# A change to a kernel

A Trainium2 kernel in raw Bass. Each change is traced through the code before it is run; then its result is given, and at the end why.

## The inputs

From the reference program:

~~~python
kernel_name = 'mk_early_fusion_d2_tok_img256_r4_ecc6dc'
~~~

The reference program's inputs, by name, type and shape:

~~~text
x: float32 [8, 1, 1024, 64]
txt: float32 [8, 32, 64]
L0_tok_d_gamma_batched: float32 [1024, 1024]
L0_tok_Wq: float32 [64, 64]
L0_tok_bq: float32 [64]
L0_tok_Wk: float32 [64, 64]
L0_tok_bk: float32 [64]
L0_tok_Wv: float32 [64, 64]
L0_tok_bv: float32 [64]
L0_tok_Wo: float32 [64, 64]
L0_tok_bo: float32 [64]
L0_tok_prelu_a: float32 []
L0_attn_qkv_w: float32 [64, 192]
L0_attn_qkv_b: float32 [192]
L0_attn_proj_w: float32 [64, 64]
L0_attn_proj_b: float32 [64]
L0_attn_rpb_table: float32 [127, 8]
L0_ffn_gate_w: float32 [64, 16]
L0_ffn_gate_b: float32 [16]
L0_ffn_w1: float32 [16, 64, 128]
L0_ffn_b1: float32 [16, 128]
L0_ffn_w2: float32 [16, 128, 64]
L0_ffn_b2: float32 [16, 64]
L0_ffn_gamma: float32 [64]
L0_ffn_beta: float32 [64]
L1_attn_Wq: float32 [64, 64]
L1_attn_Wkv: float32 [128, 64]
L1_attn_Wproj: float32 [64, 64]
L1_attn_bproj: float32 [64]
L1_ffn_ln1_w: float32 [64]
L1_ffn_ln2_w: float32 [64]
L1_ffn_wq: float32 [64, 64]
L1_ffn_wk: float32 [32, 64]
L1_ffn_wv: float32 [32, 64]
L1_ffn_wo: float32 [64, 64]
L1_ffn_router_w: float32 [8, 64]
L1_ffn_w1: float32 [8, 170, 64]
L1_ffn_w2: float32 [8, 64, 170]
L1_ffn_w3: float32 [8, 170, 64]
~~~

## The kernel

This version passes the check below. Parts that the changes do not touch are left out, as marked.

~~~python
from contextlib import ExitStack
import numpy as np
import concourse.bass as bass
from concourse import mybir
F32 = mybir.dt.float32
BF16 = mybir.dt.bfloat16
U32 = mybir.dt.uint32
ALU = mybir.AluOpType
ACT = mybir.ActivationFunctionType
AX = mybir.AxisListType
P = 128
B = 8
TX = 1024
TT = 32
N = TX + TT
C = 64
NT = 9
FULL = 8
NPAD = NT * P
BANK = 512
TH = N // 3
# ... lines 22 to 24 left out
class Names:
    def __init__(self, nc, ctx, const, stage):
        self.nc, self.ctx, self.const, self.stage = nc, ctx, const, stage
        self.side = ("left", "right")[const["building"] % 2]
# ... lines 29 to 37 left out
def enter(eng, const, who):
# ... lines 39 to 48 left out
    if who == "pe":
        left = const["psum_left"].get(no - 1)
        if left is not None:
            left(eng)
# ... lines 53 to 57 left out
def tidy(pool, const):
# ... lines 59 to 66 left out
    for n in numbers:
        if runs and runs[-1].stop == n:
            runs[-1] = range(runs[-1].start, n + 1)
        else:
            runs.append(range(n, n + 1))
# ... lines 72 to 74 left out
def ahead(sp, const):
    no = const["no"]
    fetch = const["fetch"].pop(no + 1, None)
    if fetch is None:
# ... lines 79 to 86 left out
def first_loads(sp, const):
    fetch = const["fetch"].pop(const["no"], None)
    if fetch is not None:
        fetch(sp)
def early(eng, const, who, slot):
    no = const["no"]
    parts = const["early"].get((no + 1, who), {})
    if slot in parts:
# ... lines 95 to 100 left out
        parts.pop(slot)(eng)
def not_early(eng, const, who):
    for _, part in sorted(const["early"].pop((const["no"], who), {}).items(), key=lambda x: x[0]):
        part(eng)
# ... lines 105 to 116 left out
def at_least(eng, sem, value):
    if not isinstance(value, int) or value > 0:
        eng.wait_ge(sem, value)
def by_two(eng, step):
    step(0, 0, True, False)
    for it in range(0, (B - 2) // 2):
# ... lines 123 to 126 left out
    for it in range(0, (B - 2) // 2):
# ... lines 128 to 133 left out
def token_mix(nc, a, const, ps, h_out):
# ... lines 135 to 139 left out
    with ExitStack() as ctx:
# ... lines 141 to 212 left out
        def _(pe):
# ... lines 214 to 232 left out
            def values(b, par):
                pe.wait_ge(S["k_made"], b + 1)
                for m in range(nt // 2):
                    for r in range(2):
                        mm = pe.matmul(ps[:, SIDE + r, m * C:(m + 1) * C], xT[half(r), m * P:(m + 1) * P],
                                       wf[half(r), V0:V0 + C], start=True, stop=True)
                mm.then_inc(S["v_mm"], 1)
# ... lines 240 to 245 left out
            def scores(b, i, last):
                if i == nt:
                    if last:
                        return
                    b, i = b + 1, 0
                par, n = b % 2, b * nt + i
                if i == 0:
                    pe.wait_ge(S["q_made"], b + 1)
                    pe.wait_ge(S["k_made"], b + 1)
                at_least(pe, S["g_made"], n - 1)
                for r in range(2):
                    mm = pe.matmul(ps[:, 2 * (n % 2) + r, :], k[half(r), par, i % 2, (i // 2) * P:(i // 2 + 1) * P],
                                   q[half(r), par, :], start=True, stop=True)
                mm.then_inc(S["s_mm"], 1)
# ... lines 260 to 269 left out
            def step(b, par, first, last):
                for i in range(nt):
                    scores(b, i + 1, last)
                    if not last:
                        if i == place["k"]:
                            keys(b + 1, 1 - par)
                        if i == place["v"]:
                            values(b + 1, 1 - par)
                    weigh(b, i)
                    if not last:
                        if i == place["x_turn"]:
                            x_turn(b + 1, 1 - par)
                        if i == place["q"]:
                            queries(b + 1, 1 - par)
                    if not first and i == place["y_turn"]:
                        y_turn(b - 1, 1 - par)
# ... lines 286 to 306 left out
            values(0, 0)
# ... lines 308 to 311 left out
            scores(0, 0, False)
# ... lines 313 to 338 left out
            def step(b, par, first, last):
                if not first:
                    end(b - 1, 1 - par)
                if not last:
                    x_turned(b + 1)
                if not first:
                    end_rows(b - 1, 1 - par)
                if not last:
                    projected(b + 1, 1 - par)
# ... lines 348 to 364 left out
        def _(dve):
            enter(dve, const, "dve")
            def values(b, par):
                dve.wait_ge(S["v_mm"], b + 1)
                at_least(dve, S["pv_mm"], (b - 1) * nt)
                dve.tensor_tensor(v[:, par, :, :].rearrange("p (m r) c -> p r m c", r=2),
                                  ps[:, SIDE:SIDE + 2, 0:nt // 2 * C].rearrange("p r (m c) -> p r m c", c=C),
                                  bv[:, :].unsqueeze(1).unsqueeze(1).broadcast_to([P, 2, nt // 2, C]), ALU.add)\
                    .then_inc(S["v_made"], 1)
# ... lines 374 to 379 left out
            def step(b, par, first, last):
                for i in range(nt):
                    n = b * nt + i
                    dve.wait_ge(S["s_mm"], n + 1)
                    at_least(dve, S["pv_mm"], n - 1)
                    dve.tensor_tensor(g[:, 2 * (n % 2):2 * (n % 2) + 2, :], ps[:, 2 * (n % 2):2 * (n % 2) + 2, :],
                                      gamT[:, i, :].rearrange("p (r n) -> p r n", r=2), ALU.mult).then_inc(S["g_made"], 1)
                    if not first and i == place["activate"]:
                        activate(b - 1, 1 - par)
                if not last:
                    values(b + 1, 1 - par)
# ... lines 391 to 399 left out
            values(0, 0)
# ... lines 401 to 453 left out
        def parts(x, m, slot0, n, step=1):
# ... lines 455 to 727 left out
            def step(b, par):
                for m in range(NB):
                    if b > 0 and m < 4:
                        copy_queries(b - 1, m)
                    if b > 0 and m == 4:
                        copy_last(b - 1, 1 - par)
                    difference(b, par, m)
                if b == 0:
                    measure(dve, 2, 0)
                if b + 2 < B:
                    norm(dve, b + 2, par)
                for m in range(NB):
                    low(b, m)
                if b + 3 < B:
                    measure(dve, b + 3, 1 - par)
                if b in (4, 5, 6):
                    early(dve, const, "dve", b - 3)
# ... lines 745 to 753 left out
def attend_causal(nc, a, const, ps, qt_d, kt_d, v_d, vt_d, o_d):
    stage = "cau"
    U = 4
    PPB = kt_d.shape[1]
    pairs = B * PPB
# ... lines 759 to 762 left out
    RING, MRING, QT = 4, 3, 3
    groups = []
    for t in range(3):
        q0 = t * TH
        part = [(i, max(0, i * P - q0) if i >= 2 else 0) for i in range(FULL) if i * P < q0 + TH]
        groups += [(t, part[n:n + 2]) for n in range(0, len(part), 2)]
        if TX < q0 + TH:
            groups.append((t, [(None, max(0, TX - q0))]))
    NG, NU = len(groups), sum(len(g) for _, g in groups)
    first_unit = [sum(len(g) for _, g in groups[:n]) for n in range(NG)]
    group_of = [n for n, (_, g) in enumerate(groups) for _ in g]
    third_last = [max(n for n, (t, _) in enumerate(groups) if t == x) for x in range(3)]
# ... lines 775 to 781 left out
    side = ([("max", 1, m) for m in range(AHEAD, NM)] + [("max", 2, m) for m in range(BETWEEN)]
            + [("turn", 1, w) for w in range(QT)] + [("max", 2, m) for m in range(BETWEEN, AHEAD)])
    assert len(side) % MRING == 0
    cut = [len(side) * c // NU for c in range(NU + 1)]
    with ExitStack() as ctx:
# ... lines 787 to 799 left out
        (set_up, mpart_set, ms_set, mask_set, s_mm, p_made, pv_mm, o_cp, mx_mm, mx_red, m_row, m_hi, m_r1, m_mid, c_made,
         t_mm, t_cp) = nm.sems(
            "set_up", "mpart_set", "ms_set", "mask_set", "s_mm", "p_made", "pv_mm", "o_cp", "mx_mm", "mx_red", "m_row", "m_hi",
            "m_r1", "m_mid", "c_made", "t_mm", "t_cp")
# ... lines 804 to 806 left out
        IT = pairs // U
# ... lines 808 to 812 left out
        def body(eng, step):
            for it in range(0, IT - 1):
                step(it, False)
            step(IT - 1, True)
# ... lines 817 to 835 left out
        def _(sp):
# ... lines 837 to 840 left out
            for it in range(1, IT):
                for u in range(U):
                    sp.wait_ge(pv_mm, (it * U + u + 1 - U) * NG)
# ... lines 844 to 846 left out
        def _(pool):
# ... lines 848 to 856 left out
            def step(it):
                for u in range(U):
                    pool.wait_ge(o_cp, (it * U + u + 1) * 3)
                    for g in range(4):
                        s, par = g // 2, g % 2
                        bi, pp = pair_of(it, u)
                        r = (2 * pp + s) * DV
                        dst = o_d[bi, par, r:r + DV, :].rearrange("b p n -> (b p) n")
                        pool.dma_start(dst, o[32 * g:32 * g + DV, u % 2, :]).then_inc(stored[u % 2], 16)
# ... lines 866 to 868 left out
        def _(pe):
# ... lines 870 to 872 left out
            def ring_free(pos, k, last):
                kind, ahead, n = side[pos - MRING]
                pair = k + ahead - (pos < MRING)
                if kind == "turn":
                    pe.wait_ge(t_cp, pair * QT + n + 1)
                elif last:
                    pe.wait_ge(mx_red, min(pair * NM + n + 1, pairs * NM))
                else:
                    pe.wait_ge(mx_red, pair * NM + n + 1)
            def max_scores(m, u, slot):
# ... lines 883 to 885 left out
                if s is not None:
# ... lines 887 to 899 left out
            def turn(w, slot):
                bank = ps[:, 4 + slot, :].bitcast(BF16)
                if w == QT - 1:
# ... lines 903 to 907 left out
            def side_step(it, u, pos, last):
# ... lines 909 to 917 left out
                if kind == "max":
                    max_scores(n, slot, pos % MRING)
                else:
                    turn(n, pos % MRING)
            pe.wait_ge(loads[0], NL)
            for m in range(AHEAD):
                if m >= MRING:
                    pe.wait_ge(mx_red, m - MRING + 1)
                max_scores(m, 0, m % MRING)
            for pos in range(len(side)):
                side_step(-1, U - 1, pos, False)
            def scores(it, u, g, last):
                t, parts = groups[g]
                for c, (i, off) in enumerate(parts):
# ... lines 932 to 935 left out
                    tile = FULL if i is None else i
# ... lines 937 to 939 left out
                    for s in range(2):
                        at, r0 = (bank, TT * s) if i is None else (bank + s, 0)
# ... lines 942 to 949 left out
            def values(it, u, g):
                t, parts = groups[g]
                n0 = u * NU + first_unit[g]
                if g == 0 or third_last[t - 1] == g - 1:
                    pe.wait_ge(o_cp, (it * U + u) * 3 + t)
                of_third = [x for tt, part in groups if tt == t for x, _ in part]
                for c, (i, off) in enumerate(parts):
                    pe.wait_ge(p_made, it * U * NU + n0 + c + 1)
                    r = (n0 + c) % RING
                    for s in range(2):
                        cg = 2 * s + (0 if i is None else i % 2)
                        mine = [x for x in of_third if (0 if x is None else x % 2) == cg % 2]
                        if i is None:
                            mm = pe.matmul(ps[32 * cg:32 * cg + 32, 7, off:TH], vt[:, u, s, :], p[0:2 * TT, r, 0, off:TH],
                                           start=mine[0] == i, stop=mine[-1] == i)
                        else:
                            mm = pe.matmul(ps[32 * cg:32 * cg + 32, 7, off:TH], v[:, u, i, s, :], p[:, r, s, off:TH],
                                           start=mine[0] == i, stop=mine[-1] == i)
                mm.then_inc(pv_mm, 1)
            def step(it, last):
                for u in range(U):
                    for g in range(NG):
                        if u == 0 and g == 0:
                            pe.wait_ge(t_cp, (it * U + 1) * QT)
                            scores(it, 0, 0, last)
                        if g + 1 < NG:
                            scores(it, u, g + 1, last)
                        elif u + 1 < U:
                            pe.wait_ge(t_cp, (it * U + u + 2) * QT)
                            scores(it, u + 1, 0, last)
                        values(it, u, g)
            body(pe, step)
        @block.scalar
        def _(act):
            enter(act, const, "act")
            def turned(k, u, w):
                bank = ps[:, 4 + side.index(("turn", 1, w)) % MRING, :].bitcast(BF16)
                act.wait_ge(t_mm, k * QT + w + 1)
                if w == QT - 1:
# ... lines 989 to 992 left out
                cp.then_inc(t_cp, 1)
            def step(it, last):
                def out_third(u, t):
                    act.wait_ge(pv_mm, (it * U + u) * NG + third_last[t] + 1)
                    if t == 0:
                        act.wait_ge(stored[u % 2], (it * (U // 2) + u // 2) * 64)
                    act.activation(o[:, u % 2, t * TH:(t + 1) * TH], ps[:, 7, 0:TH], ACT.Identity).then_inc(o_cp, 1)
                pending = None
                for u in range(U):
                    for g, (t, parts) in enumerate(groups):
                        for c, (i, off) in enumerate(parts):
                            n = u * NU + first_unit[g] + c
                            act.wait_ge(s_mm, it * U * NU + n + 1)
                            if n >= RING:
                                old = n - RING
                                act.wait_ge(pv_mm, it * U * NG + (old // NU) * NG + group_of[old % NU] + 1)
                            else:
                                act.wait_ge(pv_mm, it * U * NG)
                            bank = 2 * (n % 2)
                            if i is None:
# ... lines 1013 to 1016 left out
                            if not (last and u == U - 1):
                                for w in range(QT):
                                    if cut[n % NU] <= side.index(("turn", 1, w)) < cut[n % NU + 1]:
                                        turned(it * U + u + 1, (u + 1) % U, w)
                        if pending is not None:
                            out_third(*pending)
                            pending = None
                        if g == third_last[t]:
                            pending = (u, t)
                out_third(*pending)
            for w in range(QT):
                turned(0, 0, w)
            body(act, step)
        @block.vector
        def _(dve):
# ... lines 1032 to 1034 left out
            dve.wait_ge(ms_set, 1)
            dve.wait_ge(mpart_set, 1)
            def make(k, u):
                for m, (s, j, i, k0, w) in enumerate(maxes):
                    place = (m - AHEAD if m >= AHEAD else side.index(("max", 2, m))) % MRING
                    dve.wait_ge(mx_mm, k * NM + m + 1)
                    if s is None:
                        red = dve.tensor_reduce(mpart[0:2 * TT, j, 0, i:i + 1], ps[0:2 * TT, 4 + place, 0:w], AX.X, ALU.max)
                    else:
                        red = dve.tensor_reduce(mpart[:, j, s, i:i + 1], ps[:, 4 + place, 0:w], AX.X, ALU.max)
                    red.then_inc(mx_red, 1)
                dve.wait_ge(mx_red, (k + 1) * NM)
                dve.tensor_reduce(mrow[:, :, :], mpart[:, :, :, :], AX.X, ALU.max).then_inc(m_row, 1)
                dve.wait_ge(m_row, k + 1)
                at_least(dve, t_mm, k * QT)
                dve.tensor_scalar(ms_rows(RM), mrow[:, :, :], -1.0, None, ALU.mult).then_inc(m_hi, 1)
                dve.wait_ge(m_hi, k + 1)
                dve.scalar_tensor_tensor(mrest[:, :, :], mrow[:, :, :], -1.0, ms_rows(RM), ALU.mult, ALU.subtract)\
                    .then_inc(m_r1, 1)
                dve.wait_ge(m_r1, k + 1)
                dve.tensor_copy(ms_rows(RM + 1), mrest[:, :, :]).then_inc(m_mid, 1)
                dve.wait_ge(m_mid, k + 1)
                dve.tensor_tensor(ms_rows(RM + 2), mrest[:, :, :], ms_rows(RM + 1), ALU.subtract).then_inc(c_made, 1)
            def step(it, last):
                for u in range(U - 1 if last else U):
                    make(it * U + u + 1, (u + 1) % U)
            make(0, 0)
            body(dve, step)
        yield ready
def attend_heads(nc, a, const, ps, qt_d, kt_d, v_d, vt_d, o_d, corner):
    stage = "att"
    U, PPB = 4, 4
    pairs = B * PPB
# ... lines 1068 to 1080 stand in the diff
    NM = len(maxes)
    AHEAD, BETWEEN = 9, 3
    side = ([("max", 1, m) for m in range(AHEAD, NM)] + [("max", 2, m) for m in range(BETWEEN)]
            + [("turn", 1, w) for w in range(QT)] + [("max", 2, m) for m in range(BETWEEN, AHEAD)])
    assert len(side) % MRING == 0
    place = [(m - AHEAD if m >= AHEAD else side.index(("max", 2, m))) % MRING for m in range(NM)]
    sides = (2, 1, 2, 1, 1, 2, 1, 1, 2) * 2 + (2, 1, 1, 3, 1, 1, 1, 1, 2)
    cut = [sum(sides[:c]) for c in range(NU + 1)]
    assert cut[NU] == len(side) and side[cut[9] - 1][2] == 21 and side[cut[18] - 1][2] == 34
    with ExitStack() as ctx:
        nm = Names(nc, ctx, const, stage)
        qT = nm.sb("qT", [P, U, N], BF16)
        mz = nm.sb("mz", [P, 2, NT, P], BF16)
        kT = nm.sb("kT", [P, U, N], BF16)
        kz = nm.sb("kz", [P, U, 2 * TT], BF16)
        qz = nm.sb("qz", [P, U, 2 * TT], BF16)
        v = nm.sb("v", [P, U, NT, 2, DV])
        vt = nm.sb("vt", [P, U, 2, DV])
        p = nm.sb("p", [P, PRING, 2, TH])
        o = nm.sb("o", [P, 2, N])
        mpart = nm.sb("mpart", [P, NT, 2, 3])
        mrow = nm.sb("mrow", [P, NT, 2])
        mrest = nm.sb("mrest", [P, NT, 2])
        t126 = nm.sb("t126", [P, 8])
        cor = nm.sb("cor", [P, 8, 3, 160], BF16)
        craw = nm.sb("craw", [P, 160, 8])
        cdel = nm.sb("cdel", [P, 3, 160 * 8])
        (set_up, blank, mz_set, mrow_set, t_in, cor_rest, cor_hi, s_mm, p_made, pv_mm, o_cp, mx_mm, mx_red, m_row, m_hi, m_r1, m_mid,
         c_made, t_mm, t_cp) = nm.sems(
            "set_up", "blank", "mz_set", "mrow_set", "t_in", "cor_rest", "cor_hi", "s_mm", "p_made", "pv_mm", "o_cp", "mx_mm", "mx_red", "m_row",
            "m_hi", "m_r1", "m_mid", "c_made", "t_mm", "t_cp")
        stored = nm.pool_dma(const, 2)
        loads = nm.sems("load0", "load1", "load2", "load3")
# ... lines 1114 to 1117 left out
        def body(eng, step):
            for it in range(0, IT - 1):
                step(it, False)
            step(IT - 1, True)
# ... lines 1122 to 1146 left out
        def corner_part(x):
            def part(dve):
# ... lines 1149 to 1151 left out
                    dve.tensor_tensor(cdel[:, 0, :].rearrange("p (m h) -> p m h", h=8), craw[:, :, :],
                                      t126[:, :].unsqueeze(1).broadcast_to([P, 160, 8]), ALU.subtract).then_inc(cor_rest, 1)
                else:
                    dve.wait_ge(cor_hi, x)
                    dve.tensor_tensor(cdel[:, x, :].rearrange("p (m h) -> p h m", h=8),
                                      cdel[:, x - 1, :].rearrange("p (m h) -> p h m", h=8), cor[:, :, x - 1, :],
                                      ALU.subtract).then_inc(cor_rest, 1)
                dve.wait_ge(cor_rest, x + 1)
                dve.tensor_copy(cor[:, :, x, :], cdel[:, x, :].rearrange("p (m h) -> p h m", h=8)).then_inc(cor_hi, 1)
            return part
        const["early"][const["building"], "dve"] = {x + 1: corner_part(x) for x in range(3)}
        yield fetch
        @block.sync
        def _(sp):
            enter(sp, const, "sp")
            first_loads(sp, const)
            sp.wait_ge(set_up, 2)
            for u in range(U):
                if u >= 2:
                    load(sp, 0, u)
                load_last(sp, 0, u)
            for it in range(1, IT):
                for u in range(U):
                    sp.wait_ge(pv_mm, (it * U + u + 1 - U) * NG)
                    load(sp, it, u)
                    load_last(sp, it, u)
            ahead(sp, const)
        @block.gpsimd
        def _(pool):
            enter(pool, const, "pool")
            pool.memset(kz[:, :, :], 0.0).then_inc(set_up, 1)
            pool.memset(qz[:, :, :], 0.0).then_inc(set_up, 1)
            pool.memset(mz[:, :, :, :], 0.0).then_inc(mz_set, 1)
# ... lines 1185 to 1192 stand in the diff
                    pool.wait_ge(o_cp, (it * U + u + 1) * 3)
                    for g in range(4):
                        s, par = g // 2, g % 2
                        r = (2 * u + s) * DV
                        dst = o_d[bass.ds(it, 1), par, r:r + DV, :].rearrange("b p n -> (b p) n")
                        pool.dma_start(dst, o[32 * g:32 * g + DV, u % 2, :]).then_inc(stored[u % 2], 16)
            for it in range(0, IT):
                step(it)
        @block.tensor
        def _(pe):
            enter(pe, const, "pe")
            pe.wait_ge(cor_hi, 3)
            eye = const["eye16"]
            def ring_free(pos, k, last):
                kind, ahead, n = side[pos - MRING]
                pair = k + ahead - (pos < MRING)
                if kind == "turn":
                    pe.wait_ge(t_cp, pair * QT + n + 1)
                elif last:
                    pe.wait_ge(mx_red, min(pair * NM + n + 1, pairs * NM))
                else:
                    pe.wait_ge(mx_red, pair * NM + n + 1)
                apart(pe, const)
            def max_scores(m, u):
                kind, s, j, c = maxes[m]
                bank = 4 + place[m]
                if kind == "full":
                    near = j == 0 and c == 1
                    mm = pe.matmul(ps[:, bank, :], qT[half(s), u, j * P:(j + 1) * P], kT[half(s), u, c * BANK:(c + 1) * BANK],
                                   start=True, stop=not near)
                    if near:
                        for x in range(3):
                            mm = pe.matmul(ps[:, bank, 384:512], eye[:, :], cor[:, 2 * u + s, x, 0:P], start=False, stop=x == 2)
                elif kind == "keys":
# ... lines 1227 to 1235 left out
            def turn(w, u, pos):
                u = u % 2
                bank = ps[:, 4 + pos % MRING, :].bitcast(BF16)
# ... lines 1239 to 1261 left out
                    pe.wait_ge(mx_red, m)
                max_scores(m, 0)
            for pos in range(len(side)):
                side_step(-1, U - 1, pos, False)
            def scores(it, u, g, last):
                t, parts = groups[g]
                cols = slice(t * TH, (t + 1) * TH)
                for c, (_, i) in enumerate(parts):
                    unit = first_unit[g] + c
                    n = (it * U + u) * NU + unit
                    if i is None:
                        for pos in range(cut[unit], cut[unit + 1]):
                            side_step(it, u, pos, last)
                    at_least(pe, p_made, n - 1)
                    apart(pe, const)
                    bank = 2 * (n % 2)
                    near = t == 0 and i in (FULL - 1, None)
                    if i is None:
                        mm = pe.matmul(ps[0:2 * TT, bank, 0:TH], kz[:, u, :], qT[:, u, cols], start=True, stop=not near)
                    else:
                        for s in range(2):
                            mm = pe.matmul(ps[:, bank + s, 0:TH], kT[half(s), u, i * P:(i + 1) * P], qT[half(s), u, cols],
                                           start=True, stop=not near)
                    if near:
                        for s in range(2):
                            for x in range(3):
                                out = ps[s * TT:(s + 1) * TT, bank, 0:P] if i is None else ps[:, bank + s, 0:P]
                                w = cor[:, 2 * u + s, x, P:160] if i is None else cor[:, 2 * u + s, x, 0:P]
                                mm = pe.matmul(out, w, eye[:, :], start=False, stop=x == 2)
                    mm.then_inc(s_mm, 1)
                    if i is not None:
                        for pos in range(cut[unit], cut[unit + 1]):
                            side_step(it, u, pos, last)
# ... lines 1295 to 1307 stand in the diff
                                           stop=True)
                        else:
                            cg = 2 * s + i % 2
# ... lines 1311 to 1329 stand in the diff
            def out_third(it, u, t):
                act.wait_ge(pv_mm, (it * U + u) * NG + third_last[t] + 1)
                if t == 0:
                    at_least(act, stored[u % 2], (it * (U // 2) + u // 2) * 64)
                act.activation(o[:, u % 2, t * TH:(t + 1) * TH], ps[:, 7, 0:TH], ACT.Identity).then_inc(o_cp, 1)
            def step(it, pending):
                for u in range(U):
                    for g, (t, parts) in enumerate(groups):
                        for c, (_, i) in enumerate(parts):
                            n = (it * U + u) * NU + first_unit[g] + c
                            act.wait_ge(s_mm, n + 1)
                            old = n - PRING
                            if old >= 0:
                                act.wait_ge(pv_mm, (old // NU) * NG + group_of[old % NU] + 1)
                            bank = 2 * (n % 2)
                            if i is None:
                                e = act.activation(p[0:2 * TT, n % PRING, 0, :], ps[0:2 * TT, bank, 0:TH], ACT.Exp)
# ... lines 1347 to 1362 stand in the diff
            not_early(dve, const, "dve")
            dve.wait_ge(mrow_set, 1)
            dve.wait_ge(mz_set, 1)
            def turned(k):
                u = k % U
                for w in range(QT):
                    bank = ps[:, 4 + side.index(("turn", 1, w)) % MRING, :].bitcast(BF16)
                    dve.wait_ge(t_mm, k * QT + w + 1)
                    if w == 0:
                        add = dve.tensor_tensor(qT[:, u, 0:TX], qT[:, u, 0:TX], bank[:, :], ALU.add)
                    else:
                        for s in range(2):
                            add = dve.tensor_tensor(qT[half(s), u, TX:N], qT[half(s), u, TX:N],
                                                    bank[half(s), s * TT:(s + 1) * TT], ALU.add)
                    add.then_inc(t_cp, 1)
            def make(k):
                def ms_rows(x):
                    return mz[:, k % 2, :, :].rearrange("p t (s r) -> p t s r", r=C)[:, :, :, x]
                for m, (kind, s, j, c) in enumerate(maxes):
                    if m == BETWEEN and k > 0:
                        turned(k - 1)
                    dve.wait_ge(mx_mm, k * NM + m + 1)
                    bank = 4 + place[m]
                    if kind == "full":
                        red = dve.tensor_reduce(mpart[:, j, s, c:c + 1], ps[:, bank, :], AX.X, ALU.max)
                    elif kind == "keys":
                        red = dve.tensor_reduce(mpart[:, 0:FULL, s, 2],
                                                ps[:, bank, 0:FULL * TT].rearrange("p (t n) -> p t n", n=TT), AX.X, ALU.max)
                    else:
                        red = dve.tensor_reduce(mpart[0:2 * TT, FULL, 0, c:c + 1], ps[0:2 * TT, bank, 0:TH], AX.X, ALU.max)
                    red.then_inc(mx_red, 1)
                dve.wait_ge(mx_red, (k + 1) * NM)
                dve.tensor_reduce(mrow[:, 0:FULL, :], mpart[:, 0:FULL, :, :], AX.X, ALU.max).then_inc(m_row, 1)
# ... lines 1396 to 1406 left out
            def step(it, last):
                for u in range(U - 1 if last else U):
                    make(it * U + u + 1)
            make(0)
            body(dve, step)
            turned(IT * U - 1)
        yield ready
def project(nc, a, const, ps, stage, heads, D, o_d, w_in_d, bias_d, res_d, h_out, least=None):
# ... lines 1415 to 1418 left out
    with ExitStack() as ctx:
# ... lines 1420 to 1427 left out
        bias = nm.sb("bias", [P, C]) if bias_d is not None else None
# ... lines 1429 to 1461 left out
        def fetch(sp):
# ... lines 1463 to 1465 left out
            if bias_d is not None:
# ... lines 1467 to 1493 left out
        def _(pool):
# ... lines 1495 to 1512 left out
            if bias_d is not None:
                pool.wait_ge(S["w_in"], 48)
            for b in range(B):
                if NO == 2 and b + 1 < B:
                    add_parts(b + 1, (b + 1) % 2)
                if bias_d is not None:
# ... lines 1519 to 1521 left out
        def _(pe):
# ... lines 1523 to 1554 left out
            pe.wait_ge(S["w_in"], 16 * (2 if bias_d is None else 3))
# ... lines 1556 to 1577 left out
        def _(dve):
            enter(dve, const, "dve")
            def front(b, par):
# ... lines 1581 to 1585 left out
                if least is not None:
# ... lines 1587 to 1590 left out
                for i, (t0, t1) in enumerate(SPAN):
                    if least is not None:
# ... lines 1593 to 1600 left out
            def back(b, par):
                if bias_d is not None:
# ... lines 1603 to 1629 left out
def moe(nc, a, const, ps, stage, relu, E, h_in, outer, h_out, gate_w, gate_b, norm_w, w1_d, b1_d, w3_d, w2_d, b2_d,
# ... lines 1631 to 1636 left out
    U = 2
    RING = 2
# ... lines 1639 to 1647 left out
    with ExitStack() as ctx:
# ... lines 1649 to 1699 left out
        names = ("blank", "w_in", "gate_in", "vec_in", "rows_in", "e_in", "iota_set", "sel_made",
                 "b2_hi", "b2_rest", "st_made", "agg_made", "var_made", "half_set", "rstd_made", "cen_made", "xn_made",
                 "t_mm", "t_cp", "lg_mm", "lg_made", "max_made", "gap_made",
# ... lines 1703 to 1718 left out
        def beside(k, par, first, last, n, end_parts, route_parts):
            for name, part in end_parts:
                if place[name] == n and not first:
                    part(k - 1, 1 - par)
            for name, part in route_parts:
                if place[name] == n and not last:
                    part(k + 1, 1 - par)
# ... lines 1726 to 1790 left out
        def first_stats(dve):
            for _, part in norm_parts[:-1]:
                part(dve, 0, 0)
        const["early"][const["building"], "dve"] = {1: first_stats, 2: lambda dve: norm(dve, 0, 0)}
        def left(pe):
            pe.wait_ge(S["add_made"], MK)
        const["psum_left"][const["building"]] = left
        yield fetch
        @block.sync
        def _(sp):
            enter(sp, const, "sp")
            first_loads(sp, const)
            sp.wait_ge(S["blank"], 3 if relu else 2)
# ... lines 1804 to 1825 left out
            def step(k, par, first, last):
                if not last and not (isinstance(k, int) and k == MK - 2):
                    sp.wait_ge(S["xn_made"], k + 1)
                    load(sp, k + 2, par)
                if k == MK - 1:
                    ahead(sp, const)
                end_rows(k)
                if not first:
                    store(k - 1)
# ... lines 1835 to 1839 left out
        def _(pool):
            enter(pool, const, "pool")
            pool.memset(gw[:, :, :], 0.0).then_inc(S["blank"], 1)
            if relu:
                pool.memset(b2[:, 0, :, :], 0.0).then_inc(S["blank"], 1)
            pool.memset(stk[:, :, :], 0.0).then_inc(S["blank"], 1)
# ... lines 1846 to 1848 left out
            pool.wait_ge(S["blank"], 3 if relu else 2)
# ... lines 1850 to 1871 left out
            def step(k, par, first, last):
                for n in range(NH):
                    beside(k, par, first, last, n, end_parts, route_parts)
                    if last and n == 7:
                        early(pool, const, "pool", 1)
# ... lines 1877 to 1883 left out
            for _, part in end_parts:
                part(MK - 1, (MK - 1) % 2)
# ... lines 1886 to 1888 left out
        def _(pe):
# ... lines 1890 to 1898 left out
            def logits(j, par):
                pe.wait_ge(S["t_cp"], j + 1)
# ... lines 1901 to 1930 left out
            def up1(at):
                k, par, n = at
                if n == 0:
                    pe.wait_ge(S["t_cp"], k + 1)
# ... lines 1935 to 1970 left out
            def step(k, par, first, last):
                for n in range(NH):
                    two, one = over(k, par, n + 2, last), over(k, par, n + 1, last)
                    if two:
                        up1(two)
                    if one:
                        spread(one)
                        if not relu:
                            up3(one)
                    down(k, par, n)
                    beside(k, par, first, last, n, end_parts, route_parts)
            pe.wait_ge(S["gate_in"], 16 * 4)
            for _, part in route_parts:
                part(0, 0)
# ... lines 1985 to 1997 left out
        def _(act):
            enter(act, const, "act")
            def turned(j, par):
                act.wait_ge(S["t_mm"], j + 1)
                act.activation(x1[:, par, :], ps[:, SIDE, 0:EN], ACT.Identity).then_inc(S["t_cp"], 1)
# ... lines 2003 to 2014 left out
            def step(k, par, first, last):
                for n in range(NH):
                    m, r = hr(n), (par * NH + n) % RING
                    act.wait_ge(S["z_mm"], k * NH + n + 1)
                    at_least(act, S["g_made" if relu else "sw_made"], k * NH + n - RING + 1)
                    if relu:
                        zb = 2 * r
                        act.activation(act1[0:m, r, :, :], ps[0:m, zb:zb + 2, 0:EN], ACT.Relu, bias=b1[0:m, n:n + 1])\
                            .then_inc(S["act_made"], 1)
                    else:
                        act.activation(act1[0:m, r, :, :], ps[0:m, 0:2, 0:EN], ACT.Silu).then_inc(S["act_made"], 1)
                    beside(k, par, first, last, n, end_parts, route_parts)
            for _, part in route_parts:
                part(0, 0)
            act.wait_ge(S["rows_in"], NROWS)
            steps(act, step)
            for _, part in end_parts:
                part(MK - 1, (MK - 1) % 2)
        @block.vector
        def _(dve):
# ... lines 2035 to 2136 left out
            route_parts = (*((name, lambda j, par, part=part: part(dve, j, par)) for name, part in norm_parts),
# ... lines 2138 to 2161 left out
            dve.wait_ge(S["blank"], 3 if relu else 2)
            for name, part in route_parts[len(norm_parts):]:
                part(0, 0)
# ... lines 2165 to 2175 left out
            for _, part in end_parts:
                part(MK - 1, (MK - 1) % 2)
        yield ready
def expert_units(nc, a, const, ps, stage, h_in, outer, h_out, gate_w, norm_w, w1_d, w3_d, w2_d, sel_d):
# ... lines 2180 to 2198 left out
    with ExitStack() as ctx:
# ... lines 2200 to 2239 left out
        names = ("blank", "w_in", "gate_in", "vec_in", "rows_in", "e_in", "iota_set", "half_set", "sel_made",
# ... lines 2241 to 2255 left out
        def side_parts(step, parts):
            for name, part in parts:
                j = at(step, place[name])
                if j is not None:
                    part(j)
# ... lines 2261 to 2288 left out
        def _(sp):
            enter(sp, const, "sp")
            first_loads(sp, const)
            sp.wait_ge(S["blank"], 2)
# ... lines 2293 to 2315 left out
        def _(pool):
            enter(pool, const, "pool")
            pool.memset(gw[:, :, :], 0.0).then_inc(S["blank"], 1)
            pool.memset(stk[:, :, :], 0.0).then_inc(S["blank"], 1)
# ... lines 2320 to 2357 left out
        def _(pe):
# ... lines 2359 to 2423 left out
            for step in range(FIRST, LAST):
# ... lines 2425 to 2438 left out
                for e in range(E):
                    j = at(step, gate_step[e])
                    if j is not None:
# ... lines 2442 to 2475 left out
        def _(dve):
# ... lines 2477 to 2549 left out
            for n in range(FIRST, LAST):
                if n == -13:
                    dve.wait_ge(S["iota_set"], 1)
                    dve.wait_ge(S["blank"], 2)
# ... lines 2554 to 2560 left out
                for e in range(E):
                    j = at(n, gate_step[e] + 1)
                    if j is not None:
# ... lines 2564 to 2566 left out
def linear_attn(nc, a, const, ps, h_in, o_d):
    H, D = 8, 8
    DV = D + 1
    with ExitStack() as ctx:
# ... lines 2571 to 2591 left out
        names = ("w_in", "zeroed", "ones_set", "st_made", "agg_made", "var_made", "half_set", "rstd_made",
                 "xn_made", "xt_mm", "xt_cp", "kv_mm", "q_mm", "kneg_made", "qneg_made", "kexp_made", "qexp_made",
                 "kf_made", "qf_made", "va_made", "cx_mm", "cb_made", "o_mm", "o_cp")
# ... lines 2595 to 2654 left out
            def step(b, par, more):
                if more:
                    sp.wait_ge(S["xn_made"], (b + 1) * NT)
                    load(sp, b + 2, par)
# ... lines 2659 to 2661 left out
        def _(pool):
# ... lines 2663 to 2665 left out
            for b in range(0, B):
                if b + 1 < B:
                    root(pool, b + 1)
                pool.wait_ge(S["o_cp"], b * 3 + 3)
                pool.dma_start(o_d[bass.ds(b, 1), 0].rearrange("b r n -> (b r) n"), o[:, :]).then_inc(S["stored"], 16)
        @block.tensor
        def _(pe):
# ... lines 2673 to 2683 left out
            def step(b, par, first, last):
# ... lines 2685 to 2692 left out
                at_least(pe, S["o_cp"], b * 3)
# ... lines 2694 to 2713 left out
        def _(act):
# ... lines 2715 to 2722 left out
            def step(b, par, first, last):
                at_least(act, S["cx_mm"], b)
                for c, (t0, t1) in enumerate(TILES):
                    n = rows(t0)
                    act.wait_ge(S["kneg_made"], b * 3 + c + 1)
                    act.activation(va[0:n, t0:t1, 0:C],
                                   ps[0:n, 3 + c, 0:(t1 - t0) * P].rearrange("p (t c) -> p t c", c=P)[:, :, C:P],
                                   ACT.Identity).then_inc(S["va_made"], 1)
                    act.activation(kexp[0:n, t0:t1, :], kneg[0:n, t0:t1, :], ACT.Exp).then_inc(S["kexp_made"], 1)
                for j in range(3):
                    act.wait_ge(S["qneg_made"], b * 3 + j + 1)
                    act.activation(qexp[:, j * TH:(j + 1) * TH], qneg[:, j * TH:(j + 1) * TH], ACT.Exp).then_inc(S["qexp_made"], 1)
                if not last:
                    copy_turned(b + 1)
                at_least(act, S["stored"], b * 16)
                for j in range(3):
                    act.wait_ge(S["o_mm"], b * 3 + j + 1)
                    act.activation(o[:, j * TH:(j + 1) * TH], ps[0:H * DV, j, 0:TH], ACT.Identity).then_inc(S["o_cp"], 1)
# ... lines 2741 to 2778 left out
def causal_prep(nc, a, const, ps, h_in, u_d, qt_d, kt_d, v_d, vt_d):
    HQ, HK, D = 4, 2, 16
    HR = HQ + HK
    with ExitStack() as ctx:
# ... lines 2783 to 2833 left out
        def slots(x, slot0, n, step=1):
# ... lines 2835 to 2896 left out
            def step(b, par):
                bi = bass.ds(b, 1)
                if b == B - 1:
                    ahead(sp, const)
                if b + 4 < B:
                    sp.wait_ge(S["cen_made"], b + 3)
                    load(sp, b + 4, par)
                for e in ("dve", "act"):
                    sp.wait_ge(S[f"{e}_cp"], (b + 1) * len(by_engine[e]))
                sp.dma_start(qt_d[bi].rearrange("b u w p n -> p (b u w) n"), qT[:, par, :, :]).then_inc(qk_out[par], 16)
                sp.dma_start(kt_d[bi].rearrange("b u p n -> p (b u) n"), kT[:, par, :, :]).then_inc(qk_out[par], 16)
# ... lines 2908 to 2924 left out
            def step(b, par):
                bi = bass.ds(b, 1)
                if b + 2 < B:
                    store_rows(b + 2, par)
                pool.wait_ge(S["vt_made"], b * 4 + 4)
                pool.wait_ge(S["v_made"], b * 6 + 6)
                for k in range(HK):
                    pool.dma_start(v_d[bi, k].rearrange("b p (t s d) -> (b p) t s d", s=2, d=32), v[:, k, :, :, :])\
                        .then_inc(S["v_out"], 16)
                pool.dma_start(vt_d[bi].rearrange("b p n -> (b p) n"), vt[:, :, :, :].rearrange("p k s d -> p (k s d)"))\
                    .then_inc(S["v_out"], 16)
# ... lines 2936 to 2940 left out
        def _(pe):
# ... lines 2942 to 2966 left out
            def stacks_turn(b):
                pe.wait_ge(S["low_made"], b * 2 + 2)
                for c, (kind, i, _) in enumerate(TURNS):
# ... lines 2970 to 2973 left out
                    if kind is not None:
# ... lines 2975 to 2992 left out
        def _(act):
# ... lines 2994 to 3000 left out
            def values(b, c):
                t0, t1 = TILES[c]
                act.wait_ge(S["st_rope"], b * 3 + c + 1)
                act.wait_ge(S["tu_rope"], b * 6 + 2 * c + 2)
                got = ps[:, QKV + c, 0:(t1 - t0) * P].rearrange("p (t c) -> p t c", c=P)
                for k in range(HK):
                    act.activation(v[:, k, t0:t1, :, 0:D],
                                   got[:, :, 96 + k * D:96 + (k + 1) * D].unsqueeze(2).broadcast_to([P, t1 - t0, 2, D]),
                                   ACT.Identity).then_inc(S["v_made"], 1)
# ... lines 3010 to 3024 left out
            def step(b, par, first, last):
# ... lines 3026 to 3031 left out
                values(b, 0)
                if not first:
                    copy_stacks(b - 1, 1 - par, mine[2:3])
                values(b, 1)
                if not first:
                    copy_stacks(b - 1, 1 - par, mine[3:])
                values(b, 2)
# ... lines 3039 to 3074 left out
        def _(dve):
# ... lines 3076 to 3112 left out
            def copy_stacks(b, par, turns):
                for c in turns:
# ... lines 3115 to 3118 left out
                    if kind is not None:
# ... lines 3120 to 3222 left out
def program(nc, a, out):
    with ExitStack() as ctx:
# ... lines 3225 to 3266 left out
        def build(no):
# ... lines 3268 to 3270 left out
            if const["fetch"][no] is None:
# ... lines 3272 to 3300 left out
~~~

## The check

Each version is built for the chip and then run in the instruction-level simulator with its race detector on. The run must end, and the outputs must be finite and agree with the reference within bounds. A version can fail by a data race, a semaphore race, a deadlock, NaN or inf, wrong values, a read of memory that it has not written, or a refusal by the build. The simulator fills memory that was never written with NaN and refuses most reads of bytes that still belong to an earlier tile.

## Change 1, to the kernel above

~~~diff
--- before.py
+++ after.py
@@ -1068,13 +1068,13 @@
     IT = pairs // U
     D = 8
     DV = D + 1
-    QT, MRING, PRING = 2, 3, 9
+    QT, MRING, PRING = 2, 3, 18
     units = [(t, i) for t in range(3) for i in (*range(FULL), None)]
-    groups = [(t, [(t, i) for i in part]) for t in range(3) for part in ((0, 1, 2, 3), (4, 5, 6, 7, None))]
+    groups = [(t, [(t, i) for i in part]) for t in range(3) for part in ((*range(FULL), None),)]
     NU, NG = len(units), len(groups)
     first_unit = [sum(len(g) for _, g in groups[:n]) for n in range(NG)]
     group_of = [n for n, (_, g) in enumerate(groups) for _ in g]
-    third_last = [2 * t + 1 for t in range(3)]
+    third_last = list(range(3))
     maxes = [("full", s, j, c) for j in range(FULL) for c in range(2) for s in range(2)]
     maxes.insert(21, ("query", 0, 0, 0))
     maxes += [("query", 0, 0, c) for c in range(1, 3)] + [("keys", s, 0, 0) for s in range(2)]
@@ -1185,8 +1185,9 @@
             pool.wait_ge(mz_set, 1)
             pool.memset(vt[2 * TT:P, :, :, :], 0.0).then_inc(blank, 1)
             pool.wait_ge(blank, 1)
-            pool.memset(p[2 * TT:P, PRING - 1, :, :], 0.0).then_inc(blank, 1)
-            pool.wait_ge(blank, 2)
+            for i in range(2):
+                pool.memset(p[2 * TT:P, NT * i + FULL, :, :], 0.0).then_inc(blank, 1)
+                pool.wait_ge(blank, 2 + i)
             tidy(pool, const)
             def step(it):
                 for u in range(U):
@@ -1295,13 +1296,12 @@
             def values(it, u, g):
                 t, parts = groups[g]
                 n0 = (it * U + u) * NU + first_unit[g]
-                if g % 2 == 0:
-                    at_least(pe, o_cp, (it * U + u) * 3 + t)
+                at_least(pe, o_cp, (it * U + u) * 3 + t)
                 for c, (_, i) in enumerate(parts):
                     pe.wait_ge(p_made, n0 + c + 1)
                     r = (n0 + c) % PRING
                     if i is None:
-                        pe.wait_ge(blank, 2)
+                        pe.wait_ge(blank, 3)
                     for s in range(2):
                         if i is None:
                             mm = pe.matmul(ps[64 * s:64 * s + DV, 7, 0:TH], vt[:, u, s, :], p[:, r, 0, :], start=False,
@@ -1311,19 +1311,17 @@
                             mm = pe.matmul(ps[32 * cg:32 * cg + DV, 7, 0:TH], v[:, u, i, s, :], p[:, r, s, :], start=i < 2,
                                            stop=i == FULL - 1)
                 mm.then_inc(pv_mm, 1)
-            def step(it, last):
-                for u in range(U):
-                    for g in range(NG):
-                        if u == 0 and g == 0:
-                            pe.wait_ge(t_cp, (it * U + 1) * QT)
-                            scores(it, 0, 0, last)
-                        if g + 1 < NG:
-                            scores(it, u, g + 1, last)
-                        elif u + 1 < U:
-                            pe.wait_ge(t_cp, (it * U + u + 2) * QT)
-                            scores(it, u + 1, 0, last)
-                        values(it, u, g)
-            body(pe, step)
+            def start(k):
+                pe.wait_ge(t_cp, (k + 1) * QT)
+                scores(k // U, k % U, 0, k >= pairs - U)
+            start(0)
+            for k in range(pairs):
+                for g in range(NG):
+                    if g + 1 < NG:
+                        scores(k // U, k % U, g + 1, k >= pairs - U)
+                    elif k + 1 < pairs:
+                        start(k + 1)
+                    values(k // U, k % U, g)
         @block.scalar
         def _(act):
             enter(act, const, "act")
@@ -1347,16 +1345,14 @@
                             else:
                                 e = act.activation(p[:, n % PRING, :, :], ps[:, bank:bank + 2, 0:TH], ACT.Exp)
                             e.then_inc(p_made, 1)
-                            if pending is not None and g % 2 == 1:
-                                out_third(*pending)
-                                pending = None
-                        if g == third_last[t]:
-                            pending = (it, u, t)
-                return pending
-            pending = None
+                            if c == 0 and len(pending) == 2:
+                                out_third(*pending.pop(0))
+                        pending.append((it, u, t))
+            pending = []
             for it in range(IT):
-                pending = step(it, pending)
-            out_third(*pending)
+                step(it, pending)
+            for left in pending:
+                out_third(*left)
         @block.vector
         def _(dve):
             enter(dve, const, "dve")
~~~

### Trace

1. Hunks in order.
 - Constants: `PRING` 9 to 18 (buffer `p`). `groups` goes from six groups (4 and 5 units) to three of 9 units, so `NG` goes 6 to 3. `third_last` goes from [1,3,5] to [0,1,2].
 - Pool: the zeroing of `p[64:128, 8]` becomes slots `NT * i + FULL` = 8 and 17, and `blank` ends at 3.
 - PE `values`: the `o_cp` wait runs for every group, and the `blank` wait becomes 3.
 - PE driver: `step`/`body` becomes a flat loop over pairs with `start(k)`, which also looks ahead over the old `it` boundary.
 - Act: `pending` becomes a list, with bank 7 copied out two groups late.

2. Space. `qT` and `kT` name BF16, and `v`, `p`, `o` use the default of `nm.sb`, whose definition is left out. Taking 4 bytes, `p` is 18*2*352*4 = 50688 bytes, up from 25344. The others are `qT` 8448, `kT` 8448, `mz` 4608, `kz`+`qz` 1024, `v` 2592, `vt` 288, `o` 8448, `mpart`/`mrow`/`mrest`/`t126` 392, `cor` 7680, `craw` 5120 and `cdel` 15360. The sum is 113096 bytes. The Trainium skill's page on SBUF gives about 208 KiB usable on trn2. The stage alone fits, but `Names` alternates left and right sides, so a neighbouring stage shares the space, and its tensors are left out. The joint total cannot be formed. This stays a risk of a build refusal.

3. Numbering. `units` is three times 9 = 27, `first_unit` = [0,9,18], and `group_of` is 0 for units 0 to 8, 1 for 9 to 17, 2 for 18 to 26. With G = 3k+t, group G holds global units 9G to 9G+8. The `sides` table and its asserts use `NU` = 27 only: `side` has 28+3+2+6 = 39 entries, cut[9] = 13 (index 12, m = 21), cut[18] = 26 (index 25, m = 34). Both asserts still hold.

4. Slots of `p`. Does an ordinary unit ever land in a zeroed slot, or a text unit in another? Text units have n = 9G+8, so n % 18 is 8 for even G and 17 for odd G. Ordinary units have n % 9 < 8. Partitions 64 to 127 of slots 8 and 17 keep their zeros, since the Exp there writes `p[0:2 * TT, ...]`. The full-partition moving operand `p[:, r, 0, :]` is covered by the Exp and the memset.

5. `blank`. The `vt` memset gives 1, slot 8 gives 2, slot 17 gives 3, each followed by its wait (1, 2, 3) before the next increment. PE waits 3 before either text matmul. The memset and Act's Exp touch disjoint partitions. That access closes at `pe.wait_ge(blank, 3)`.

6. Reuse of `p`. Act at unit n waits `pv_mm` for n-18. At n = 18, old = 0 and the wait is 1, that is values(G=0). At n = 27, old = 9 gives 2. At n = 45, old = 27 gives 1*3+0+1 = 4, and unit 27 belongs to G = 3. At n = 863, old = 845 gives 31*3 + group_of[8] + 1 = 94, and unit 845 is in G = 93. `mm.then_inc(pv_mm, 1)` sits on the group's last matmul, and by the Trainium skill's TensorE page matmuls complete in program order, so one increment covers the group.

7. Does the ring of 18 deadlock against nine-unit groups? PE order is scores(0), scores(1), values(0), scores(2), values(1), and so on. In scores(G+1) the last unit is n = 9G+17, whose `at_least(pe, p_made, n - 1)` asks for 9G+16, so Exps up to unit 9G+15. The last of these needs unit 9G-3 consumed, in group G-1, and values(G-1) stands before scores(G+1). values(G) then asks for `p_made` 9G+9, already below that. No cycle arises here.

8. Bank 7. values(G) waits `o_cp` >= 3k+t = G, so copies 0 to G-1 are done. Act issues the copy of G-1 when c == 0 in group G+1, after the Exp of unit 9G+9, because the list then holds G-1 and G. That Exp needs the first unit of scores(G+1), issued before values(G), and `pv_mm` for unit 9G-9, in group G-1. `out_third` itself waits `pv_mm` >= 3k+t+1 = G, met by values(G-1), which precedes scores(G+1). While Act blocks there, PE's scores(G+1) may stall on `p_made`, but values(G-1) is ahead of it in the queue.

9. First and last trips. At G = 0 and 1 the list has 0 and 1 entries at c == 0, so nothing is popped. values(0) needs `o_cp` 0. Group 2 pops copy 0, and values(1) comes after scores(2), so it is served. At the end, group 95 pops copy 93, which values(94) needs. The remainder [94, 95] is drained by the final loop: copy 94 waits `pv_mm` 95, raises `o_cp` to 95, values(95) runs, and copy 95 waits 96. No bank 7 write overlaps a read: values(G) starts only after copy G-1, and copy G starts only after the increment of values(G).

10. Could the accumulation flags be upset? Within one group i = 0,1 open the four quadrants with start, 2 to 7 add, and the text unit adds with `start=False` into quadrants 0 and 2, which the even tiles opened. Each quadrant has its own zero region per the Trainium skill's PSUM page, and the third is no longer split. This closes.

11. Output buffer `o`. The t == 0 copy of pair k waits `stored[u % 2]` at (k//2)*64. For k = 2 that is 64, the four DMAs of pair 0. Pool issues those at `o_cp` >= 3, and copies 0 to 2 precede copy 6 on Act. Pair k+2's DMAs cannot start before its own copies, so increments on one semaphore stay separated.

12. Score banks 0 to 3. Unit n writes bank 2*(n%2), last read by Exp n-2, and `p_made` >= n-1 covers it also across the new `start(k + 1)` at an old `it` boundary.

13. New overlap over `it`. For k = 3, `start(4)` waits `t_cp` >= 10 and then runs scores(1,0,0) before values(3, 2). Turn matmuls for pair 4 lie in pair 3's side steps, all issued by scores of G = 11. DVE's `turned(4)` runs inside `make(5)` at m = 3, needing `mx_mm` of pair 5 for m = 0 to 2, which stand before the turns in `side`. DVE waits on nothing from `pv_mm`. For k+1 = 31, `turned(IT*U - 1)` runs after the last make. So the wait is met.

14. Does the lookahead touch a slot being loaded, or wait on a load that waits on it? SP loads pair j after `pv_mm` >= (j-3)*3, that is all values of pair j-4, whose scores precede them. Side steps in the first third of pair k+1 are only ("max", 1, ...), for pair k+2. Its load waits for pair k-2. The ("max", 2) steps of pair k+1, for pair k+3, wait for pair k-1, fully issued before `start(k+1)`. No cycle. The flag `k >= pairs - U` equals it == 7, as before. The bodies of `side_step` and `load` are left out.

15. Weighing. Ring reuse, bank 7, `blank`, stores and loads all close by counts. The riskiest new access is PE's bank 7 write in values(G) against Act's copy, delayed by one more group; `at_least(pe, o_cp, (it * U + u) * 3 + t)` closes it. What stays open is the joint SBUF space, with about 25 KiB added to `p` beside an unseen neighbour, and the unseen helper `apart`. The forecast is a pass.

Verdict before the run: it passes the check (chance of passing: 83 in 100).

### Result

The version passed the check. It also gave the right result on a Trainium2 chip.

## Why change 1 passed

A near version deadlocked:

~~~text
DeadlockException: Deadlock detected!
simulate(): machine quiescent with 17 timeline(s) still parked — deadlock:
  core 0 I-16003: parked on SemWait { wait: SyncWait { sync_type: semaphore, id: 180, ant_name: Some("att_s_mm"), wait_mode: sem_ge_imm, wait_value: Some(109), wait_reg: None }, receive_overhead_ns: 4 }
  core 0 I-18953: parked on SemWait { wait: SyncWait { sync_type: semaphore, id: 184, ant_name: Some("att_mx_mm"), wait_mode: sem_ge_imm, wait_value: Some(195), wait_reg: None }, receive_overhead_ns: 7 }
[cut]
~~~

From that version to this one:

~~~diff
--- before.py
+++ after.py
@@ -1312,17 +1312,15 @@
                                            stop=i == FULL - 1)
                 mm.then_inc(pv_mm, 1)
-            def step(it, last):
-                for u in range(U):
-                    for g in range(NG):
-                        if u == 0 and g == 0:
-                            pe.wait_ge(t_cp, (it * U + 1) * QT)
-                            scores(it, 0, 0, last)
-                        if g + 1 < NG:
-                            scores(it, u, g + 1, last)
-                        elif u + 1 < U:
-                            pe.wait_ge(t_cp, (it * U + u + 2) * QT)
-                            scores(it, u + 1, 0, last)
-                        values(it, u, g)
-            body(pe, step)
+            def start(k):
+                pe.wait_ge(t_cp, (k + 1) * QT)
+                scores(k // U, k % U, 0, k >= pairs - U)
+            start(0)
+            for k in range(pairs):
+                for g in range(NG):
+                    if g + 1 < NG:
+                        scores(k // U, k % U, g + 1, k >= pairs - U)
+                    elif k + 1 < pairs:
+                        start(k + 1)
+                    values(k // U, k % U, g)
         @block.scalar
         def _(act):
~~~

The place most likely to break is the `o_cp` wait in `values` for the last third of every fourth pair. Number the thirds G = 3k+t. `values` for G waits on `at_least(pe, o_cp, (it * U + u) * 3 + t)`, so it needs copies 0 to G-1 of bank 7. The scalar engine issues copy G-1 only at `if c == 0 and len(pending) == 2:` in third G+1, after the Exp of unit 9G+9. The tensor engine must therefore issue that unit's scores before `values` for G.

In the near version, `elif u + 1 < U:` gives no lookahead at u = 3. At G = 11 the scalar engine has issued copies 0 to 9, so `o_cp` stops at 10 while `values` needs 11. Copy 10 stands behind the Exp of unit 108. That Exp waits for `att_s_mm` 109, the printed value, and those scores come only after `values` for G = 11. The `att_mx_mm` wait of 195 = 5*37+10 is pair 5, m = 9, whose matmul lies in pair 4's side steps. It is likely a consequence. The tensor engine's own line is cut from the message.

The flat loop calls `start(k + 1)` before `values` for every pair but the last. The drain `for left in pending:` serves the end. The rule comes from the code.

The trace in hindsight. The forecast was right. Step 8 decided it: the Exp before copy G-1 "needs the first unit of scores(G+1), issued before values(G)". Step 9 closed the first and last trips. Step 13 examined the old `it` boundary only for `t_cp` and never named the `o_cp` cycle that the lookahead there prevents, although step 8's order covers it. The sums and counts in steps 2, 3, 6, 7, 13 and 14 recount correctly. 

The build settles the joint space left open in step 2, and the simulator pass, for this run, the unseen `apart`, `side_step` and `load` of steps 14 and 15. Step 2's 4-byte default for `nm.sb` was an assumption. The chip run also gave the right result.

To carry over. When a change delays a consumer's copy until after later work, check at every loop boundary that the producer issues that later work before it waits for the copy. Include the outer-loop seam and the final drain.
